# Splitting the final Strassen product and its output into two column halves to shorten the kernel's tail (tensor, vector, sync and scalar streams)

A Trainium2 kernel in raw Bass, reviewed for correctness before it was run.

## The reference

~~~python
import numpy as np
import jax
import jax.numpy as jnp
def _softmax(x, axis=-1):
    return jax.nn.softmax(x, axis=axis)
def _gelu(x):
    return jax.nn.gelu(x, approximate=True)
def _silu(x):
    return jax.nn.silu(x)
def _sigmoid(x):
    return jax.nn.sigmoid(x)
def _layernorm(x, axis=-1, eps=1e-05):
    m = jnp.mean(x, axis=axis, keepdims=True)
    v = jnp.var(x, axis=axis, keepdims=True)
    return (x - m) / jnp.sqrt(v + eps)
def _scatter_add(tgt, idx, src, axis=0):
    return tgt.at[idx].add(src)
def _segment_sum(src, seg, n):
    return jax.ops.segment_sum(src, seg, n)
kernel_name = 'mk_gnn_preln_d2_gnn_r8_d3d61d'
def setup_inputs(seed: int=0):
    np.random.seed(seed)
    _w = jnp.asarray
    def _rec_inputs():
        import jax
        import jax.numpy as jnp
        _gk = jax.random.key(seed)
        x = 0.5 + 0.2886 * jax.random.normal(jax.random.fold_in(_gk, 1), (1250, 1024), jnp.float32)
        src = jax.random.randint(jax.random.fold_in(_gk, 2), (20000,), 0, 1250, jnp.int32)
        dst = jax.random.randint(jax.random.fold_in(_gk, 3), (20000,), 0, 1250, jnp.int32)
        _o = jnp.argsort(dst, stable=True)
        src = src[_o]
        dst = dst[_o]
        edge_weight = jax.random.uniform(jax.random.fold_in(_gk, 12), (20000,), jnp.float32, 0.0, 0.999998)
        return (x, src, dst, edge_weight)
    x, src, dst, edge_weight = _rec_inputs()
    def _L0_gnn_setup():
        import jax, jax.numpy as jnp
        import numpy as np
        N_NODES = 6250
        N_EDGES = 100000
        IN_SIZE = 1024
        EMB = 500
        key = jax.random.key(seed)
        ks = jax.random.split(key, 9)
        x = jax.random.uniform(ks[0], (N_NODES, IN_SIZE), dtype=jnp.float32)
        edge_index = jax.random.randint(ks[1], (2, N_EDGES), 0, N_NODES, dtype=jnp.int32)
        edge_weight = jax.random.uniform(ks[2], (N_EDGES,), dtype=jnp.float32)
        s = 0.05
        wenc = jax.random.normal(ks[3], (EMB, IN_SIZE), dtype=jnp.float32) * s
        benc = jax.random.normal(ks[4], (EMB,), dtype=jnp.float32) * s
        wdec = jax.random.normal(ks[5], (IN_SIZE, EMB), dtype=jnp.float32) * s
        bdec = jax.random.normal(ks[6], (IN_SIZE,), dtype=jnp.float32) * s
        conv_weight = jax.random.normal(ks[7], (EMB, EMB), dtype=jnp.float32) * 0.1
        lin_weight = jax.random.normal(ks[8], (EMB, EMB), dtype=jnp.float32) * 0.1 + jnp.eye(EMB, dtype=jnp.float32)
        return {'x': x, 'edge_index': edge_index, 'edge_weight': edge_weight, 'wenc': wenc, 'benc': benc, 'wdec': wdec, 'bdec': bdec, 'conv_weight': conv_weight, 'lin_weight': lin_weight}
    _L0_gnn_all = _L0_gnn_setup()
    _L0_gnn_in = {k: v for k, v in _L0_gnn_all.items() if k in ('wenc', 'benc', 'wdec', 'bdec', 'conv_weight', 'lin_weight')}
    del _L0_gnn_all
    def _L1_gnn_setup():
        import jax, jax.numpy as jnp
        import numpy as np
        N = 2500
        E = 40000
        D_IN = 1024
        D_OUT = 1024
        key = jax.random.key(seed)
        k1, k2, k3, k4 = jax.random.split(key, 4)
        x = jax.random.normal(k1, (N, D_IN), dtype=jnp.float32)
        edge_index = jax.random.randint(k2, (2, E), 0, N, dtype=jnp.int64)
        W = jax.random.normal(k3, (D_OUT, D_IN), dtype=jnp.float32) * (1.0 / np.sqrt(D_IN))
        b = jax.random.normal(k4, (D_OUT,), dtype=jnp.float32) * 0.01
        return {'x': x, 'edge_index': edge_index, 'W': W, 'b': b}
    _L1_gnn_all = _L1_gnn_setup()
    _L1_gnn_in = {k: v for k, v in _L1_gnn_all.items() if k in ('W', 'b')}
    del _L1_gnn_all
    return {'x': x, 'src': src, 'dst': dst, 'edge_weight': edge_weight, 'L0_gnn_wenc': _L0_gnn_in['wenc'], 'L0_gnn_benc': _L0_gnn_in['benc'], 'L0_gnn_wdec': _L0_gnn_in['wdec'], 'L0_gnn_bdec': _L0_gnn_in['bdec'], 'L0_gnn_conv_weight': _L0_gnn_in['conv_weight'], 'L0_gnn_lin_weight': _L0_gnn_in['lin_weight'], 'L1_gnn_W': _L1_gnn_in['W'], 'L1_gnn_b': _L1_gnn_in['b']}
def reference(x, src, dst, edge_weight, L0_gnn_wenc, L0_gnn_benc, L0_gnn_wdec, L0_gnn_bdec, L0_gnn_conv_weight, L0_gnn_lin_weight, L1_gnn_W, L1_gnn_b):
    import jax
    import jax.numpy as jnp
    def _L0_gnn_ref(x, edge_index, edge_weight, wenc, benc, wdec, bdec, conv_weight, lin_weight):
        import jax, jax.numpy as jnp
        import numpy as np
        N_NODES = 6250
        N_EDGES = 100000
        IN_SIZE = 1024
        EMB = 500
        h = jax.nn.sigmoid(x @ wenc.T + benc)
        h2 = h @ conv_weight
        src, dst = (edge_index[0], edge_index[1])
        msgs = h2[src] * edge_weight[:, None]
        agg = jax.ops.segment_sum(msgs, dst, num_segments=x.shape[0])
        hout = agg + h @ lin_weight.T
        p = hout @ wdec.T + bdec
        return p
    def _L1_gnn_ref(x, edge_index, W, b):
        import jax, jax.numpy as jnp
        import numpy as np
        N = 2500
        E = 40000
        D_IN = 1024
        D_OUT = 1024
        num_nodes = x.shape[0]
        self_idx = jnp.arange(num_nodes, dtype=edge_index.dtype)
        ei = jnp.concatenate([edge_index, jnp.stack([self_idx, self_idx], axis=0)], axis=1)
        row, col = (ei[0], ei[1])
        h = jnp.einsum('nd,od->no', x, W) + b
        deg = jnp.zeros((num_nodes,), dtype=h.dtype).at[row].add(1.0)
        deg_inv_sqrt = deg ** (-0.5)
        norm = deg_inv_sqrt[row] * deg_inv_sqrt[col]
        msg = norm[:, None] * h[col]
        out = jax.ops.segment_sum(msg, row, num_segments=num_nodes)
        return out
    edge_index = jnp.stack([src, dst])
    h = jnp.maximum(_layernorm(x, axis=-1), 0.0)
    x = x + _L0_gnn_ref(h, edge_index, edge_weight, L0_gnn_wenc, L0_gnn_benc, L0_gnn_wdec, L0_gnn_bdec, L0_gnn_conv_weight, L0_gnn_lin_weight)
    h = jnp.maximum(_layernorm(x, axis=-1), 0.0)
    x = x + _L1_gnn_ref(h, edge_index, L1_gnn_W, L1_gnn_b)
    return x
_drawn_inputs = setup_inputs
def setup_inputs(seed=0):
    import zlib
    import numpy as np
    out = dict(_drawn_inputs(seed))
    spreads = {}
    factors = {'L0_gnn_benc': 2.943, 'L0_gnn_bdec': 8.0, 'L1_gnn_b': 64.0}
    for name, (base, spread) in spreads.items():
        noise = np.random.default_rng([zlib.crc32(name.encode()), seed]).standard_normal(out[name].shape)
        drawn = base * np.exp(spread * noise) if base else spread * noise
        out[name] = jnp.asarray(drawn.astype(out[name].dtype))
    for name, factor in factors.items():
        out[name] = (out[name] * factor).astype(out[name].dtype)
    return out
~~~

## The kernel before

This version passed the check below.

Parts that the change does not touch are left out, as marked.

~~~python
from contextlib import ExitStack
import concourse.bass as bass
from concourse import mybir
ALU = mybir.AluOpType
ACT = mybir.ActivationFunctionType
AX = mybir.AxisListType.X
F32 = mybir.dt.float32
F32R = mybir.dt.float32r
F16 = mybir.dt.float16
BF16 = mybir.dt.bfloat16
I32 = mybir.dt.int32
N = 1250
E = 20000
DIM = 1024
EMB = 500
PB = 125
NB = 10
FB = 4
KB = 8
NG = 5
GN = 250
NWIN = 250
WD = 5
WE = 128
STEP = 8
NSAMP = E // STEP
KEYS = WD * NB
GB = 2
BATCH = 4 * GB
HW = NWIN // 2 + 1
NBATCH = (NWIN + BATCH - 1) // BATCH
NU = NWIN // WD
EPS = 1e-5
GSCALE = 1024.0
MAGIC = 12582912.0
CH = E // PB
SCRATCH = 4096
NXN = 6
NHOT = 3
WARM = 60
BANKS = [(0, 0, 500), (1, 500, 1000), (2, 1000, 1250)]
SBUF0 = 4224
R1 = 5984
RA = R1 + 13120
A_SLOT = 10016
RC = RA + NG * A_SLOT
RH = RC + 25024
H_SLOT = 8000
RW = RH + NG * H_SLOT
RZ = RW + 32000
Z_SLOT = 16000
RN = RZ + 2 * Z_SLOT
RX = RN + 4064
RG = RW + NB * 4096
RB = RG + NB * 4096
REND = 225152
QUART = 8192
UNIT = 2016
RFREE = R1 + 7 * QUART
ORDER = (5, 2, 1, 6, 3, 4, 7)
TERMS = {5: ((0, 0, -1), (0, 1, 1)), 2: ((1, 0, 1), (1, 1, -1)), 1: ((0, 0, 1), (1, 1, 1)), 6: ((1, 1, 1),),
         3: ((0, 1, 1), (1, 1, 1)), 4: ((0, 0, 1), (1, 0, 1)), 7: ((0, 0, 1),)}
FINAL = ((3, 0, 1), (3, 1, 1), (4, 1, 0), (7, 0, 0))
# ... lines 64 to 87 left out
def build(nc, x, src, dst, ew, dst_s, sd_rows, w_rows, wenc, benc, conv, lin, wdec, W, b, out):
    ctx = ExitStack()
    def sem(name):
        return ctx.enter_context(nc.semaphore(name))
# ... lines 92 to 131 left out
    C = at("C", RC, [128, NB, N], F16)
# ... lines 133 to 180 left out
    RQ = RFREE + 3 * UNIT
# ... lines 182 to 184 left out
    B_OF = {5: "B22", 2: "B11", 1: "S1", 6: "S6", 3: "B12", 4: "B21", 7: "S7"}
# ... lines 186 to 207 left out
    ps_all = ctx.enter_context(nc.psum_tensor("ps", [128, 8, 512], F32))
    ps = [ps_all[:, i, :] for i in range(8)]
    rows_d = nc.dram_tensor("rows_scratch", (2, N), F32).ap()
    dinv_d = nc.dram_tensor("dinv_scratch", (1, N), F32).ap()
    x1_d = nc.dram_tensor("x1_scratch", (NB, PB, DIM), F32).ap()
    clo_d = nc.dram_tensor("clo_scratch", (NB, PB, NB * PB), F16).ap()
    SLOTS = [("enc", g, f) for g in range(NG) for f in range(FB)] + [("conv", k) for k in range(NB)]
    NE = NG * FB
    SPLIT = 4 * GN // WD // BATCH
# ... lines 217 to 228 left out
    V_SUMS = (0, 1, 2, 4)
# ... lines 230 to 241 left out
    SEQ = [("u", u, k) for u in range(NG) for k in range(KB)] + [("w", u, m) for u in range(NG) for m in ORDER]
    bank8 = {item: (2 + n) % 8 for n, item in enumerate(SEQ)}
    before8 = {item: SEQ[n - 8] if n >= 8 else None for n, item in enumerate(SEQ)}
    def turn_bank(k, h):
        return 5 - h if k in (1, 3) else 6 + h
    def agg_bank(g, fo):
        return (g * FB + fo) % 6
    def dec_bank(k, c):
        return (2 * k + c) % 6
    def one(n):
        return [(i,) for i in range(n)]
    GF = [(g, f) for g in range(NG) for f in range(FB)]
    KC = [(k, c) for k in range(NB) for c in range(2)]
    d_d5 = signal("d_d5", [()], 16)
    d_xn = [signal(f"d_xn{i}", [(k,) for k in range(i, NB, NXN)], 16) for i in range(NXN)]
    d_we = [signal(f"d_we{f}", [()], 16) for f in range(FB)]
    d_be = signal("d_be", [()], 16)
    d_gat = [signal(f"d_gat{i}", [()], 16) for i in range(4)]
    d_cv = signal("d_cv", [()], 16)
    d_lin = signal("d_lin", [()], 16)
    d_dinv = signal("d_dinv", [()], 16)
    d_drow = signal("d_drow", [()], 16)
    d_wd = signal("d_wd", [()], 16)
    d_x1 = [signal(f"d_x1_{k}", [("x",), ("away",), ("biased",)], 16) for k in range(NB)]
    d_bb = signal("d_bb", [()], 16)
    d_B = {name: signal(f"d_{name}", [()], 16) for name in ("B22", "B11", "B12", "B21")}
    d_out = signal("d_out", [(u, half, c, i) for u in range(NG) for _, half, c in FINAL for i in range(2)], 16)
    made_p = signal("made_p", [("identf0",), ("identf",), ("thr",), ("iota",)])
    made_v = signal("made_v", [("ones",), ("thr_half",), ("identh",), ("identb",), ("loops",)])
    d16_ok = signal("d16_ok", [()])
    spread = signal("spread", [()])
    counted = signal("counted", one(2))
    row_ok = signal("row_ok", one(2))
    x_seen = signal("x_seen", [(k,) for k in V_SUMS])
    sums_ok = signal("sums_ok", [(k, what) for k in range(NB) if k not in V_SUMS for what in ("mean", "var")])
    agg_ok = signal("agg_ok", [(k,) for k in V_SUMS])
    NORMS = [(0, 2), (2, 4), (4, 6), (6, 8), (8, 10)]
    norm_of = [n for n, (c0, c1) in enumerate(NORMS) for _ in range(c0, c1)]
    rstd_ok = signal("rstd_ok", one(len(NORMS)))
    norm_ok = signal("norm_ok", one(len(NORMS)))
    BH = [(k, h) for k in range(NB) for h in range(2)]
    relu_a = signal("relu_a", [(k, h) for k in range(NB) if k != 1 for h in range(2)])
    relu_v = signal("relu_v", [(1,)])
    z_turned = signal("z_turned", BH)
    zhi_ok = signal("zhi_ok", BH)
    zlo_ok = signal("zlo_ok", BH)
    whi_p = signal("whi_p", [(0,)])
    whi_a = signal("whi_a", [(f,) for f in range(1, FB)])
    wlo_ok = signal("wlo_ok", one(FB))
    enc_done = signal("enc_done", GF)
    hhi_ok = signal("hhi_ok", GF)
    hlo_ok = signal("hlo_ok", GF)
    one_row = signal("one_row", one(4))
    key_ok = signal("key_ok", [("s",), ("key",), ("got",), ("w",)])
    key_turn = signal("key_turn", one(2))
    edge_ok = signal("edge_ok", [()])
    parts_ok = signal("parts_ok", [()])
# ... lines 299 to 322 left out
    dinv_ok = signal("dinv_ok", [()])
    va_ok = signal("va_ok", one(NB))
    turn_keys = [(g, fo, n) for (g, fo), t in turns.items() for n in range(len(t))] + [("d", 0), ("d", 1)]
    turned = signal("turned", turn_keys)
    ct_ok = signal("ct_ok", turn_keys)
    wdhi_ok = signal("wdhi_ok", one(FB))
    wdlo_ok = signal("wdlo_ok", one(FB))
    dec_done = signal("dec_done", KC)
    x1_ok = signal("x1_ok", KC)
    ve_ok = signal("ve_ok", one(NB))
    sqk_ok = signal("sqk_ok", one(NB))
    nb2_ok = signal("nb2_ok", one(NB))
    ghi_ok = signal("ghi_ok", one(NB))
    t32_ok = signal("t32_ok", KC)
    glo_p = signal("glo_p", [(k, c) for k in range(NB - 1) for c in range(2)])
    glo_v = signal("glo_v", [(NB - 1, c) for c in range(2)])
    u_done = signal("u_done", [e[1:] for e in SEQ if e[0] == "u"])
    u_put = signal("u_put", [e[1:] for e in SEQ if e[0] == "u"])
    bias_ok = signal("bias_ok", one(NB))
    Bsum_ok = signal("Bsum_ok", [(m,) for m in (1, 6, 7, 3, 4)])
    Bhi_ok = signal("Bhi_ok", [(m,) for m in ORDER])
    Blo_ok = signal("Blo_ok", [(m,) for m in ORDER])
    W_SEQ = [e[1:] for e in SEQ if e[0] == "w"]
    S_ok = signal("S_ok", [(u, m) for u in range(NG) for m in (5, 2, 1, 6, 7)])
    Shi_ok = signal("Shi_ok", W_SEQ)
    Slo_ok = signal("Slo_ok", W_SEQ)
    w_done = signal("w_done", W_SEQ)
    term_ok = signal("term_ok", [(u, m, n) for u, m in W_SEQ for n in range(len(TERMS[m]))])
    def last_term(u, m):
        return term_ok.at(u, m, len(TERMS[m]) - 1)
    g_made = signal("g_made", one(2))
    g_in = signal("g_in", one(3), 16)
    g_full, g_empty = sem("g_full"), sem("g_empty")
    g_sums = signal("g_sums", [(k, what) for k in range(NB) for what in ("sum", "turn0", "turn1")])
    g_take = signal("g_take", [(k, what) for k in range(NB) for what in ("lo", "turn0", "turn1")])
    g_put = signal("g_put", one(NB), 16)
    g_dq = signal("g_dq", [()])
    clt_in = [signal(f"clt_in{i}", [("v", k) for k in range(i, NB, 2)] + [("u", u) for u in range(NG)], 16)
              for i in range(2)]
    clt_used = signal("clt_used", [("v", k) for k in range(NB)] + [("u", u) for u in range(NG)])
    vs, As, gs = Steps(sem("vector_step")), Steps(sem("scalar_step")), Steps(sem("general_step"))
    def sync(q):
        def load_xn(k):
            q.dma_start(xn[k % NXN][:, :], x[k]).then_inc(*d_xn[k % NXN].up(k))
        def load_we(f):
            q.dma_start(we32[f][:, :, :], wenc[f]).then_inc(*d_we[f].up())
        q.dma_start(d5[0:5, :], dst_s).then_inc(*d_d5.up())
        load_xn(0)
        load_xn(1)
        load_we(0)
# ... lines 373 to 405 left out
        q.dma_start(dinv_row[0:PB, :], dinv_d.to_broadcast([PB, N])).then_inc(*d_drow.up())
        q.wait_ge(*agg_done.at(1, FB - 1))
        q.dma_start(wd32[:, :, :], wdec).then_inc(*d_wd.up())
        q.wait_ge(*agg_done.at(NG - 1, FB - 1))
        for k in range(NB):
            q.dma_start(x1[:, k, :], x[k]).then_inc(*d_x1[k].up("x"))
# ... lines 412 to 415 left out
        with q.If(general > 0):
            for k in range(NB):
                if k >= 2:
                    q.wait_ge(*clt_used.at("v", k - 2))
                load_clt(k % 2, "v", k)
        q.wait_ge(*dec_done.at(NB - 1, 1))
        q.wait_ge(*glo_p.at(NB - 2, 1))
        q.wait_ge(*glo_v.at(NB - 1, 1))
        for name, load in d_B.items():
            q.dma_start(B32[name][:, :, :], W[int(name[1]) - 1, int(name[2]) - 1]).then_inc(*load.up())
        for k in range(NB):
            q.wait_ge(*bias_ok.at(k))
            q.dma_start(x1_d[k], x1[0:PB, k, :]).then_inc(*d_x1[k].up("away"))
        with q.If(general > 0):
            for u in range(NG):
                for i in range(2):
                    q.wait_ge(*(clt_used.at("u", u - 1) if u else clt_used.at("v", NB - 1)))
                    load_clt(i, "u", u)
        q.wait_ge(*u_done.at(NG - 1, KB - 1))
        for k in range(NB):
            q.wait_ge(*d_x1[k].at("away"))
            q.dma_start(x1b[0:PB, k, :], x1_d[k]).then_inc(*d_x1[k].up("biased"))
        for u in range(NG):
            for m, half, c in FINAL:
                k, cs = 2 * u + half, slice(512 * c, 512 * c + 512)
                q.wait_ge(*term_ok.at(u, m, [t[:2] for t in TERMS[m]].index((half, c))))
                for i, (r0, r1) in enumerate(((0, 120), (120, PB))):
                    q.dma_start(out[k * PB + r0:k * PB + r1, cs], x1b[r0:r1, k, cs]).then_inc(*d_out.up(u, half, c, i))
        q.wait_ge(*d_out.at(NG - 1, 0, 0, 1))
    def gpsimd(p):
        p.memset(identf[:, :], 0.0).then_inc(*made_p.up("identf0"))
        p.wait_ge(*made_p.at("identf0"))
        p.affine_select(out=identf[:, :], in_=identf[:, :], compare_op=ALU.not_equal, fill=1.0, base=0,
                        pattern=[[-1, 128]], channel_multiplier=1).then_inc(*made_p.up("identf"))
        p.iota(thr[:, :], [[WD * HW, 2]], base=0, channel_multiplier=WD,
               allow_small_or_imprecise_dtypes=True).then_inc(*made_p.up("thr"))
        for g in range(NG - 1):
            p.memset(f32(hhi[g][:, 0, :]), 1.0).then_inc(*one_row.up(g))
        p.wait_ge(*d16_ok.at())
        p.iota(iota_s[:, :, :], [[1, 128], [0, GB]], base=0, channel_multiplier=0,
               allow_small_or_imprecise_dtypes=True).then_inc(*made_p.up("iota"))
        def gather(t):
            p.wait_ge(*row_ok.at(t))
            where = bass.IndirectOffsetOnAxis(ap=row_i[0:HW, t:t + 1], axis=0)
            p.indirect_dma_start(sdw[0:HW, t].rearrange("p a e -> p (a e)"), None, sd_rows, where
                                 ).then_inc(*d_gat[2 * t].up())
            p.indirect_dma_start(ww[0:HW, t, :], None, w_rows, where).then_inc(*d_gat[2 * t + 1].up())
        p.wait_ge(*relu_v.at(1))
        p.wait_ge(*d_we[0].at())
        p.tensor_copy(wehi[0][:, :, :], we32[0][:, :, :]).then_inc(*whi_p.up(0))
# ... lines 466 to 481 left out
        for k in range(NB):
            d_ap = C[0:PB, k, k * PB:(k + 1) * PB]
            p.tensor_tensor(d_ap, d_ap, loops[0:PB, 0:PB], ALU.add).then_inc(*diagC.up(k))
        for k in range(NB - 1):
            for c in range(2):
# ... lines 487 to 492 left out
        def row_sum(u, m):
            one_of, other, op = {5: ((0, 0), (0, 1), ALU.add), 2: ((1, 0), (1, 1), ALU.add), 1: ((0, 0), (1, 1), ALU.add),
                                 6: ((1, 0), (0, 0), ALU.subtract), 7: ((0, 1), (1, 1), ALU.subtract)}[m]
            if u:
                p.wait_ge(*w_done.at(u - 1, m))
            p.tensor_tensor(S32[m][:, :, :], quarter(u, *one_of), quarter(u, *other), op).then_inc(*S_ok.up(u, m))
        def row_lo(u, m):
            i = {3: 0, 4: 1}.get(m)
            of = S32[m][:, :, :] if i is None else quarter(u, i, i)
            o_ap = Slo[m][:, :, :] if i is None else Ulo[u][:, 4 * i:4 * i + 4, i * PB:i * PB + PB]
            p.wait_ge(*Shi_ok.at(u, m))
            p.tensor_tensor(o_ap, of, f32(Shi[W_SEQ.index((u, m)) % 6][:, :, :]), ALU.subtract).then_inc(*Slo_ok.up(u, m))
        p.wait_ge(*Blo_ok.at(3))
        p.wait_ge(*bias_ok.at(NB - 1))
        for u in range(NG):
# ... lines 508 to 511 left out
            if u == 0:
                row_lo(u, 2)
                p.wait_ge(*u_done.at(NG - 1, KB - 1))
                row_sum(u, 1)
                row_sum(u, 6)
# ... lines 517 to 524 left out
    def scalar(a):
# ... lines 526 to 643 left out
        def split_A(g, s0):
# ... lines 645 to 648 left out
            if g >= 2:
                a.wait_ge(*agg_done.at(g - 2, FB - 1))
            a.activation(Ahi[g % 2][0:PB, s0:s0 + 5, :], A32[g][0:PB, s0:s0 + 5, :], ACT.Copy).then_inc(*ahi_ok.up(g, s0))
        def agg_evac(g, fo):
            if (g, fo) == (0, 0):
                a.wait_ge(*one_row0.at())
            a.wait_ge(*agg_done.at(g, fo))
            a.activation(ouhi[g][0:PB, fo, :], ps[agg_bank(g, fo)][0:PB, 0:GN], ACT.Copy).then_inc(*ouhi_ok.up(g, fo))
        def degree(k):
# ... lines 658 to 662 left out
        def turn_put(g, fo, n, k, js):
            bank = 6 + n
            put = ps[bank][0:PB, :].bitcast(F16).rearrange("p (j c) -> p j c", c=128)[:, :, 0:PB]
            m, j0, j1 = len(js), js[0], js[-1] + 1
            a.wait_ge(*turned.at(g, fo, n))
            a.activation(C[0:PB, j0:j1, k * PB:(k + 1) * PB], put[:, 0:m], ACT.Copy)
            a.activation(C[0:PB, k, j0 * PB:j1 * PB].rearrange("p (j c) -> p j c", j=m), put[:, m:2 * m], ACT.Copy
# ... lines 670 to 689 left out
        for half in range(2):
            a.wait_ge(*turned.at("d", half))
            for i in range(5):
                k = 5 * half + i
                ins = a.activation(C[0:PB, k, k * PB:(k + 1) * PB],
                                   ps[6 + half][0:PB, :].bitcast(F16)[:, i * 128:i * 128 + PB], ACT.Copy)
            ins.then_inc(*ct_ok.up("d", half))
        def norm2_root(k):
            a.wait_ge(*ve_ok.at(k))
# ... lines 699 to 713 left out
        def u_evac(u):
            for k in range(KB):
                a.wait_ge(*u_done.at(u, k))
                a.activation(U32[u][:, k, :], ps[bank8["u", u, k]][:, 0:GN], ACT.Copy).then_inc(*u_put.up(u, k))
        def W_hi(m):
            if m in (2, 5):
# ... lines 720 to 722 left out
            if ORDER.index(m) < 5:
                for k in range(2 * ORDER.index(m), 2 * ORDER.index(m) + 2):
                    a.wait_ge(*d_x1[k].at("away"))
            a.activation(Bhi[m][:, :, :], B32[B_OF[m]][:, :, :], ACT.Copy).then_inc(*Bhi_ok.up(m))
        def row_hi(u, m):
            n = W_SEQ.index((u, m))
            if n >= 6:
                a.wait_ge(*w_done.at(*W_SEQ[n - 6]))
            if m in (3, 4):
                i = m - 3
                a.wait_ge(*u_put.at(u, KB - 1))
                of = U32[u][:, 4 * i:4 * i + 4, i * PB:i * PB + PB]
            else:
                a.wait_ge(*S_ok.at(u, m))
                of = S32[m][:, :, :]
            a.activation(Shi[n % 6][:, :, :], of, ACT.Copy).then_inc(*Shi_ok.up(u, m))
        for u in range(NG):
            u_evac(u)
            if u == 1:
                for m in (5, 2, 1):
                    W_hi(m)
            if u == 2:
                W_hi(6)
                W_hi(3)
            if u == 3:
                row_hi(0, 5)
                row_hi(0, 2)
        row_hi(0, 1)
        W_hi(4)
        row_hi(0, 6)
        W_hi(7)
        for n, (u, m) in enumerate(W_SEQ):
            if n >= 4:
                row_hi(u, m)
    def vector(v):
        v.memset(onesf[:, :], 1.0).then_inc(*made_v.up("ones"))
        v.memset(col["degx"][:, :], 0.0)
        v.memset(col["vx"][:, :], 0.0).then_inc(*vs.up())
        zeros = vs.now()
        v.wait_ge(*made_p.at("thr"))
        v.tensor_scalar(thr_half[:, :], thr[:, :], 0.5, None, ALU.subtract).then_inc(*made_v.up("thr_half"))
        v.wait_ge(*made_p.at("identf"))
        v.tensor_copy(identh[:, :], identf[:, :]).then_inc(*made_v.up("identh"))
        v.tensor_copy(identb[:, :], identf[:, :]).then_inc(*made_v.up("identb"))
        v.tensor_copy(loops[:, :], identf[:, :]).then_inc(*made_v.up("loops"))
        def norm_stats(k):
            t = xn[k % NXN]
            v.wait_ge(*d_xn[k % NXN].at(k))
            v.bn_stats(stats[0:PB, k, 0, :], t[0:PB, 0:512])
            v.bn_stats(stats[0:PB, k, 1, :], t[0:PB, 512:1024]).then_inc(*x_seen.up(k))
            v.wait_ge(*x_seen.at(k))
            v.bn_aggr(mv[0:PB, k, :], stats[0:PB, k].rearrange("p a s -> p (a s)")).then_inc(*agg_ok.up(k))
        def find_windows(t):
            v.wait_ge(*counted.at(t))
            v.tensor_scalar(cnt[0:HW, t:t + 1], cnt[0:HW, t:t + 1], 0.5, NSAMP / 2 - 1.0, ALU.mult, ALU.add).then_inc(*vs.up())
            v.wait_ge(*vs.now())
            v.tensor_scalar(row_i[0:HW, t:t + 1], cnt[0:HW, t:t + 1], 0.0, None, ALU.max).then_inc(*row_ok.up(t))
        def with_eps(c0, c1, scale=1.0):
            return v.tensor_scalar(col["ve"][0:PB, c0:c1], mv[0:PB, c0:c1, 1], scale, EPS, ALU.mult, ALU.add)
        def norm_step(n):
            c0, c1 = NORMS[n]
            cs = slice(c0, c1)
            var, d = col["ve"][0:PB, cs], col["rstd"][0:PB, cs]
            y, t, t2 = (col[name][0:PB, cs] for name in ("ry", "rt", "rt2"))
            for k in range(c0, c1):
                v.wait_ge(*(agg_ok.at(k) if k in V_SUMS else sums_ok.at(k, "var")))
# ... lines 789 to 795 left out
            v.wait_ge(*vs.now())
            v.tensor_scalar(y.bitcast(I32), var.bitcast(I32), -0.5, float(0x5F3759DF), ALU.mult, ALU.add).then_inc(*vs.up())
            for new in (y, y, d):
                v.wait_ge(*vs.now())
# ... lines 800 to 805 left out
            v.wait_ge(*rstd_ok.at(n))
            v.scalar_tensor_tensor(col["nb"][0:PB, cs], mv[0:PB, cs, 0], -1.0, d, ALU.mult, ALU.mult).then_inc(*norm_ok.up(n))
        def z_lo(k):
            g, i = divmod(k, 2)
# ... lines 810 to 848 left out
        def edge_keys():
            src_i = sdw[0:HW, :, 0, :]
            K = [k[0:HW] for k in kf]
            v.wait_ge(*d_gat[0].at())
            v.wait_ge(*d_gat[2].at())
            v.tensor_scalar(K[1], src_i, 1.0 / PB, -0.496, ALU.mult, ALU.add).then_inc(*vs.up())
            scaled = vs.now()
            v.tensor_copy(K[0], src_i)
            v.wait_ge(*scaled)
            v.tensor_scalar(K[3], K[1], MAGIC, None, ALU.add).then_inc(*vs.up())
            rounded = vs.now()
            for t in range(2):
# ... lines 861 to 863 left out
            v.wait_ge(*vs.now())
            v.scalar_tensor_tensor(kb[0:HW, 0], K[1], -float(PB), K[0], ALU.mult, ALU.add).then_inc(*key_ok.up("s"))
            v.tensor_tensor(K[4], K[1], K[2], ALU.add).then_inc(*vs.up())
            v.wait_ge(*vs.now())
            v.tensor_copy(kb[0:HW, 1], K[4]).then_inc(*key_ok.up("key"))
# ... lines 869 to 871 left out
            v.wait_ge(*vs.now())
            v.tensor_reduce(got[0:HW, :], K[5].rearrange("p a e -> p (a e)"), AX, ALU.add).then_inc(*key_ok.up("got"))
        def edge_weights():
            K = [k[0:HW] for k in kf]
# ... lines 876 to 946 left out
        with v.If(general > 0):
# ... lines 948 to 967 left out
            for k in range(NB):
# ... lines 969 to 991 left out
                v.wait_ge(*zeros)
                v.tensor_reduce(col["degx"][0:PB, k:k + 1], lo, AX, ALU.add).then_inc(*gs.up())
                for half in range(2):
                    view = ps[6 + half][0:PB, :].bitcast(F16).rearrange("p (j c) -> p j c", c=128)[:, :, 0:PB]
                    v.wait_ge(*g_sums.at(k, f"turn{half}"))
                    if k:
                        v.wait_ge(*g_put.at(k - 1))
                    v.tensor_copy(g_clt[0:PB, 5 * half:5 * half + 5, :], view[:, 0:5, :]).then_inc(*g_take.up(k, f"turn{half}"))
            v.wait_ge(*g_put.at(NB - 1))
            v.wait_ge(*g_take.at(NB - 1, "turn1"))
# ... lines 1002 to 1018 left out
        for g in range(NG):
            for fo in range(FB):
# ... lines 1021 to 1023 left out
                if g == 0:
                    for k in range(fo * 4 + 1, min(NB, fo * 4 + 4), 2):
                        v.wait_ge(*diagC.at(k))
                        v.tensor_reduce(col["deg"][0:PB, k:k + 1], C[0:PB, k, :], AX, ALU.add).then_inc(*deg_v.up(k))
                if g == 1:
                    if fo == 0:
# ... lines 1030 to 1038 left out
            if g == 0:
                y, t, t2, deg = (col[name][0:PB, :] for name in ("ry", "rt", "rt2", "dr"))
                v.wait_ge(*deg_a.at(NB - 2))
                v.wait_ge(*deg_v.at(NB - 1))
                v.tensor_tensor(deg, col["deg"][0:PB, :], col["degx"][0:PB, :], ALU.add).then_inc(*dr_ok.up())
                v.wait_ge(*sq_ok.at())
                v.reciprocal(y, col["sq"][0:PB, :]).then_inc(*vs.up())
# ... lines 1046 to 1049 left out
                v.wait_ge(*vs.now())
                v.tensor_scalar(t, t2, -0.5, 1.5, ALU.mult, ALU.add).then_inc(*vs.up())
                v.wait_ge(*vs.now())
                v.tensor_tensor(col["dinv"][0:PB, :], t, y, ALU.mult).then_inc(*dinv_ok.up())
                v.wait_ge(*dinv_ok.at())
                v.tensor_scalar(col["dsc"][0:PB, :], col["dinv"][0:PB, :], 1.0 / GSCALE, None, ALU.mult).then_inc(*vs.up())
        dsc_ready = vs.now()
        with v.If(general > 0):
# ... lines 1058 to 1075 left out
        v.wait_ge(*va_ok.at(NB - 1))
        v.tensor_tensor(col["vx"][0:PB, :], col["va"][0:PB, :], col["vx"][0:PB, :], ALU.add).then_inc(*vs.up())
        v.wait_ge(*vs.now())
        v.tensor_tensor(col["vb"][0:PB, :], col["vx"][0:PB, :], col["dinv"][0:PB, :], ALU.mult).then_inc(*vs.up())
        vb_ready = vs.now()
        def residual(k, c):
            r = x1[0:PB, k, 512 * c:512 * c + 512]
            v.wait_ge(*d_x1[k].at("x"))
            v.wait_ge(*dec_done.at(k, c))
            v.tensor_tensor(r, r, ps[dec_bank(k, c)][0:PB, 0:512], ALU.add).then_inc(*x1_ok.up(k, c))
        def norm2_stats(k, c):
            v.wait_ge(*x1_ok.at(k, c))
            return v.bn_stats(stats[0:PB, k, c, :], x1[0:PB, k, 512 * c:512 * c + 512])
        def norm2_step(k, n):
# ... lines 1090 to 1100 left out
            if n == 3:
                v.tensor_scalar(t, t2, -0.5, 1.5, ALU.mult, ALU.add).then_inc(*vs.up())
            if n == 4:
                v.tensor_tensor(r, t, y, ALU.mult).then_inc(*vs.up())
# ... lines 1105 to 1133 left out
        for c in range(2):
            cs = slice(512 * c, 512 * c + 512)
            v.wait_ge(*t32_ok.at(k, c))
            v.tensor_tensor(glo[k][0:PB, cs], t32[(2 * k + c) % 4][0:PB, :], ghi[k][0:PB, cs], ALU.subtract
                            ).then_inc(*glo_v.up(k, c))
        v.wait_ge(*d_bb.at())
        v.wait_ge(*vb_ready)
        v.wait_ge(*dsc_ready)
        for k in range(NB):
            v.wait_ge(*(glo_p.at(k, 1) if k < NB - 1 else glo_v.at(k, 1)))
            v.scalar_tensor_tensor(x1[0:PB, k, :], bb[0:PB, :], col["vb"][0:PB, k:k + 1], x1[0:PB, k, :], ALU.mult, ALU.add
                                   ).then_inc(*bias_ok.up(k))
        v.tensor_scalar(col["dr"][0:PB, :], col["dsc"][0:PB, :], -1.0, None, ALU.mult).then_inc(*vs.up())
        minus_ready = vs.now()
        def W_sum(m, o, one_of, other, op):
            v.tensor_tensor(B32[o][:, :, :], B32[one_of][:, :, :], B32[other][:, :, :], op).then_inc(*Bsum_ok.up(m))
        def W_lo(m):
            v.wait_ge(*Bhi_ok.at(m))
            v.tensor_tensor(Blo[m][:, :, :], B32[B_OF[m]][:, :, :], f32(Bhi[m][:, :, :]), ALU.subtract
                            ).then_inc(*Blo_ok.up(m))
        v.wait_ge(*d_B["B22"].at())
        v.wait_ge(*d_B["B11"].at())
        W_sum(1, "S1", "B11", "B22", ALU.add)
        v.wait_ge(*d_B["B12"].at())
        W_sum(6, "S6", "B11", "B12", ALU.add)
        v.wait_ge(*d_B["B21"].at())
        W_sum(7, "S7", "B21", "B22", ALU.add)
        W_sum(3, "B12", "B12", "B22", ALU.subtract)
        W_sum(4, "B21", "B21", "B11", ALU.subtract)
        for m in (5, 2, 1, 6, 3):
            W_lo(m)
        last_of = {}
        v.wait_ge(*minus_ready)
        for u, m in W_SEQ:
            v.wait_ge(*w_done.at(u, m))
            for n, (half, c, sign) in enumerate(TERMS[m]):
                k = 2 * u + half
                r = x1b[0:PB, k, 512 * c:512 * c + 512]
                scale = col["dsc" if sign > 0 else "dr"][0:PB, k:k + 1]
                if (k, c) in last_of:
                    v.wait_ge(*last_of[k, c])
                else:
                    v.wait_ge(*d_x1[k].at("biased"))
                v.scalar_tensor_tensor(r, ps[bank8["w", u, m]][0:PB, 0:512], scale, r, ALU.mult, ALU.add
                                       ).then_inc(*term_ok.up(u, m, n))
                last_of[k, c] = term_ok.at(u, m, n)
            if u == 0 and m in (5, 2):
                W_lo({5: 4, 2: 7}[m])
    def tensor(t):
        def mm(o_ap, lhsT, rhs, start, stop):
            return t.matmul(o_ap, lhsT, rhs, start=start, stop=stop)
        def mm_loaded(o_ap, lhsT, rhs, stop):
            return t.add_instruction(mybir.InstMatmult(
                name=nc.get_next_instruction_name(), engine=mybir.EngineType.PE,
                ins=[t.lower_ap(rhs), t.lower_ap(lhsT, for_matmul_weights=True)], outs=[t.lower_ap(o_ap)],
                start_tensor_calc=False, stop_tensor_calc=stop, tile_size=(128, 128), tile_position=(0, 0), ldweights=False))
        def turn_z(k):
            if k == 1:
                t.wait_ge(*counted.at(1))
                t.wait_ge(*relu_v.at(1))
            for h in range(2):
                if k != 1:
                    t.wait_ge(*relu_a.at(k, h))
                if k > 1:
                    t.wait_ge(*zlo_ok.at({2: 0, 3: 1, 4: 2}.get(k, k - 1), h))
                for j in range(4):
                    c = (4 * h + j) * 128
                    ins = t.transpose(ps[turn_bank(k, h)][:, j * PB:j * PB + PB], xn[k % NXN][0:PB, c:c + 128],
                                      identf[0:PB, 0:PB])
                ins.then_inc(*z_turned.up(k, h))
# ... lines 1204 to 1247 left out
        def conv_block(s, ws):
# ... lines 1249 to 1254 left out
            for j in range(FB):
                L, H = hlo[g][0:PB, j, n0:n0 + PB], hhi[g][0:PB, j, n0:n0 + PB]
# ... lines 1257 to 1321 left out
        def count_again():
# ... lines 1323 to 1326 left out
            for k in range(NB):
# ... lines 1328 to 1347 left out
                for half in range(2):
                    view = ps[6 + half][0:PB, :].bitcast(F16).rearrange("p (j c) -> p j c", c=128)[:, :, 0:PB]
                    for j in range(5):
                        ins = t.transpose(view[:, j, :], g_clo[0:PB, 5 * half + j, :], identh[0:PB, 0:PB])
                    ins.then_inc(*g_sums.up(k, f"turn{half}"))
        def agg_lin(g, fo):
            n = g * FB + fo
# ... lines 1355 to 1363 left out
            for j in range(FB):
                H, L = hhi[g][0:PB, j, :], hlo[g][0:PB, j, :]
# ... lines 1366 to 1370 left out
        def agg_edges(g, fo):
            o_ap, fs = ps[agg_bank(g, fo)][0:PB, 0:GN], slice(fo * PB, fo * PB + PB)
            for k in range(NB):
# ... lines 1374 to 1380 left out
                ins = mm(o_ap, lo, Ahi[g % 2][0:PB, k, :], False, k == NB - 1)
            ins.then_inc(*agg_done.up(g, fo))
        def bank_of_turn(event, n):
            same = [e for e in turn_keys[:turn_keys.index(event)] if e[-1] == n]
# ... lines 1385 to 1387 left out
        def aggregate():
            for g in range(NG):
                for fo in range(FB):
                    agg_lin(g, fo)
                for fo in range(FB):
                    agg_edges(g, fo)
                    for n, (k, js) in enumerate(turns.get((g, fo), ())):
# ... lines 1395 to 1398 left out
                        for i, j in enumerate(js):
                            t.transpose(view[:, i * 128:i * 128 + PB], C[0:PB, k, j * PB:(j + 1) * PB], identh[0:PB, 0:PB])
                            ins = t.transpose(view[:, (m + i) * 128:(m + i) * 128 + PB], C[0:PB, j, k * PB:(k + 1) * PB],
                                              identh[0:PB, 0:PB])
                        ins.then_inc(*turned.up(g, fo, n))
            for half in range(2):
                view = bank_of_turn(("d", half), half)
                for i in range(5):
                    k = 5 * half + i
                    ins = t.transpose(view[:, i * 128:i * 128 + PB], C[0:PB, k, k * PB:(k + 1) * PB], identh[0:PB, 0:PB])
                ins.then_inc(*turned.up("d", half))
        def degrees_extra():
            t.wait_ge(*g_dq.at())
# ... lines 1412 to 1417 left out
        def decode():
            for k in range(NB):
                for c in range(2):
# ... lines 1421 to 1425 left out
                    for j in range(FB):
                        K = PB + 1 if j == 0 else PB
                        H, L = ouhi[g][0:K, j, ns], oulo[g][0:PB, j, ns]
# ... lines 1429 to 1436 left out
                        ins = mm(o_ap, L, wdhi[0:PB, j, cs], False, j == FB - 1)
                    ins.then_inc(*dec_done.up(k, c))
        def bank_of(item):
            b4, bank = before8[item], bank8[item]
            if b4 is None:
                t.wait_ge(*(ct_ok.at("d", bank - 6) if bank >= 6 else x1_ok.at(*KC[18 + bank if bank < 2 else 12 + bank])))
            else:
                t.wait_ge(*(u_put.at(*b4[1:]) if b4[0] == "u" else last_term(*b4[1:])))
            return ps[bank]
        def u_mm(k, bank, u, d):
            o_ap, ct = bank[:, 0:GN], C[0:PB, d, u * GN:(u + 1) * GN]
            ks = slice(k * 128, (k + 1) * 128)
# ... lines 1449 to 1465 left out
        def u_group(u, extra):
            if u == 0:
                for ks in (range(0, 6), range(6, 8)):
# ... lines 1469 to 1474 left out
                    for k in ks:
                        u_mm(k, banks[k], u, NB - 1).then_inc(*u_done.up(u, k))
                return
            for k in range(KB):
                bank = bank_of(("u", u, k))
                for d in range(NB - 1):
                    u_mm(k, bank, u, d)
                if extra:
                    u_extra(u, [k], {k: bank})
                u_mm(k, bank, u, NB - 1).then_inc(*u_done.up(u, k))
        def w_product(u, m):
            o_ap = bank_of(("w", u, m))[0:PB, 0:512]
            H = Shi[W_SEQ.index((u, m)) % 6]
            i = {3: 0, 4: 1}.get(m)
            L = Slo[m] if i is None else Ulo[u][:, 4 * i:4 * i + 4, i * PB:i * PB + PB]
            t.wait_ge(*Shi_ok.at(u, m))
            if u == 0:
                t.wait_ge(*Bhi_ok.at(m))
            for j in range(4):
                mm(o_ap, H[:, j, :], Bhi[m][:, j, :], j == 0, False)
            if u == 0:
                t.wait_ge(*Blo_ok.at(m))
            for j in range(4):
                mm(o_ap, H[:, j, :], Blo[m][:, j, :], False, False)
            t.wait_ge(*Slo_ok.at(u, m))
            for j in range(4):
                ins = mm(o_ap, L[:, j, :], Bhi[m][:, j, :], False, j == 3)
            ins.then_inc(*w_done.up(u, m))
        def u_and_w(extra):
            for u in range(NG):
                u_group(u, extra)
            for u, m in W_SEQ:
                w_product(u, m)
        def second_half(extra):
            aggregate()
            if extra:
                degrees_extra()
            decode()
            t.wait_ge(*ct_ok.at("d", 1))
            u_and_w(extra)
        with t.If(general == 0):
            second_half(False)
        for done in (agg_done, turned, dec_done, u_done, w_done):
            done.n = 0
        with t.Else():
            count_again()
            second_half(True)
    with nc.Block() as block:
        @block.sync
        def _(eng):
            sync(eng)
        @block.gpsimd
        def _(eng):
            gpsimd(eng)
        @block.scalar
        def _(eng):
            scalar(eng)
        @block.vector
        def _(eng):
            vector(eng)
        @block.tensor
        def _(eng):
            tensor(eng)
    ctx.close()
_INS = ("x", "src", "dst", "ew", "dst_s", "sd_rows", "w_rows", "wenc", "benc", "conv", "lin", "wdec", "W", "b")
# ... lines 1540 to 1570 left out
def kernel(**inputs):
# ... lines 1572 to 1576 left out
    for name, a in _layout(**inputs).items():
        arrays[f"in_{name}_dram"] = a
        args.append(nc.dram_tensor(f"in_{name}_dram", a.shape, _mybir.dt.from_np(a.dtype), kind="ExternalInput").ap())
    out = nc.dram_tensor("out_0_dram", (N, DIM), F32, kind="ExternalOutput").ap()
# ... lines 1581 to 1584 left out
~~~

## The change

The last product, `LAST = (4, 7)`, used to finish all 512 columns before the vector engine folded it into `x1b` and the sync queue stored it. The change computes it as two 256-column halves. The vector engine can then add and scale the first half while the tensor engine is still on the second, and each half's store starts as soon as that half is ready. The 5-row remainder of the block goes out on the scalar queue, so the two queues share the issue cost.

~~~diff
--- before.py
+++ after.py
@@ -264,9 +264,10 @@
     d_wd = signal("d_wd", [()], 16)
     d_x1 = [signal(f"d_x1_{k}", [("x",), ("away",), ("biased",)], 16) for k in range(NB)]
     d_bb = signal("d_bb", [()], 16)
     d_B = {name: signal(f"d_{name}", [()], 16) for name in ("B22", "B11", "B12", "B21")}
-    d_out = signal("d_out", [(u, half, c, i) for u in range(NG) for _, half, c in FINAL for i in range(2)], 16)
+    d_out = signal("d_out", [(u, half, c, i) for u in range(NG) for m, half, c in FINAL if (u, m) != (NG - 1, ORDER[-1])
+                               for i in range(2)], 16)
     made_p = signal("made_p", [("identf0",), ("identf",), ("thr",), ("iota",)])
     made_v = signal("made_v", [("ones",), ("thr_half",), ("identh",), ("identb",), ("loops",)])
     d16_ok = signal("d16_ok", [()])
     spread = signal("spread", [()])
@@ -347,8 +348,14 @@
     Shi_ok = signal("Shi_ok", W_SEQ)
     Slo_ok = signal("Slo_ok", W_SEQ)
     w_done = signal("w_done", W_SEQ)
     term_ok = signal("term_ok", [(u, m, n) for u, m in W_SEQ for n in range(len(TERMS[m]))])
+    LAST = W_SEQ[-1]
+    half_done = signal("half_done", [()])
+    half_ok = signal("half_ok", one(2))
+    d_first = signal("d_first", [()], 16)
+    d_end = signal("d_end", [()], 16)
+    d_side = signal("d_side", one(2), 16)
     def last_term(u, m):
         return term_ok.at(u, m, len(TERMS[m]) - 1)
     g_made = signal("g_made", one(2))
     g_in = signal("g_in", one(3), 16)
@@ -437,12 +444,22 @@
             q.dma_start(x1b[0:PB, k, :], x1_d[k]).then_inc(*d_x1[k].up("biased"))
         for u in range(NG):
             for m, half, c in FINAL:
                 k, cs = 2 * u + half, slice(512 * c, 512 * c + 512)
+                if (u, m) == LAST:
+                    break
                 q.wait_ge(*term_ok.at(u, m, [t[:2] for t in TERMS[m]].index((half, c))))
                 for i, (r0, r1) in enumerate(((0, 120), (120, PB))):
                     q.dma_start(out[k * PB + r0:k * PB + r1, cs], x1b[r0:r1, k, cs]).then_inc(*d_out.up(u, half, c, i))
-        q.wait_ge(*d_out.at(NG - 1, 0, 0, 1))
+        k = 2 * (NG - 1)
+        q.wait_ge(*half_ok.at(0))
+        q.dma_start(out[k * PB:k * PB + 120, 0:256], x1b[0:120, k, 0:256]).then_inc(*d_first.up())
+        q.wait_ge(*half_ok.at(1))
+        q.dma_start(out[k * PB:k * PB + 120, 256:512], x1b[0:120, k, 256:512]).then_inc(*d_end.up())
+        q.wait_ge(*d_out.at(NG - 1, 1, 0, 1))
+        q.wait_ge(*d_first.at())
+        q.wait_ge(*d_side.at(1))
+        q.wait_ge(*d_end.at())
     def gpsimd(p):
         p.memset(identf[:, :], 0.0).then_inc(*made_p.up("identf0"))
         p.wait_ge(*made_p.at("identf0"))
         p.affine_select(out=identf[:, :], in_=identf[:, :], compare_op=ALU.not_equal, fill=1.0, base=0,
@@ -753,8 +770,13 @@
         W_hi(7)
         for n, (u, m) in enumerate(W_SEQ):
             if n >= 4:
                 row_hi(u, m)
+        k = 2 * (NG - 1)
+        for i in range(2):
+            cs = slice(256 * i, 256 * i + 256)
+            a.wait_ge(*half_ok.at(i))
+            a.dma_start(out[k * PB + 120:(k + 1) * PB, cs], x1b[120:PB, k, cs]).then_inc(*d_side.up(i))
     def vector(v):
         v.memset(onesf[:, :], 1.0).then_inc(*made_v.up("ones"))
         v.memset(col["degx"][:, :], 0.0)
         v.memset(col["vx"][:, :], 0.0).then_inc(*vs.up())
@@ -1163,9 +1185,9 @@
         for m in (5, 2, 1, 6, 3):
             W_lo(m)
         last_of = {}
         v.wait_ge(*minus_ready)
-        for u, m in W_SEQ:
+        for u, m in W_SEQ[:-1]:
             v.wait_ge(*w_done.at(u, m))
             for n, (half, c, sign) in enumerate(TERMS[m]):
                 k = 2 * u + half
                 r = x1b[0:PB, k, 512 * c:512 * c + 512]
@@ -1178,8 +1200,15 @@
                                        ).then_inc(*term_ok.up(u, m, n))
                 last_of[k, c] = term_ok.at(u, m, n)
             if u == 0 and m in (5, 2):
                 W_lo({5: 4, 2: 7}[m])
+        k = 2 * (NG - 1)
+        v.wait_ge(*last_of[k, 0])
+        for i, done in enumerate((half_done.at(), w_done.at(*LAST))):
+            r = x1b[0:PB, k, 256 * i:256 * i + 256]
+            v.wait_ge(*done)
+            v.scalar_tensor_tensor(r, ps[bank8[("w", *LAST)]][0:PB, 256 * i:256 * i + 256], col["dsc"][0:PB, k:k + 1], r,
+                                   ALU.mult, ALU.add).then_inc(*half_ok.up(i))
     def tensor(t):
         def mm(o_ap, lhsT, rhs, start, stop):
             return t.matmul(o_ap, lhsT, rhs, start=start, stop=stop)
         def mm_loaded(o_ap, lhsT, rhs, stop):
@@ -1499,13 +1528,26 @@
             t.wait_ge(*Slo_ok.at(u, m))
             for j in range(4):
                 ins = mm(o_ap, L[:, j, :], Bhi[m][:, j, :], False, j == 3)
             ins.then_inc(*w_done.up(u, m))
+        def last_product(u, m):
+            H, L = Shi[W_SEQ.index((u, m)) % 6], Slo[m]
+            bank = bank_of(("w", u, m))
+            t.wait_ge(*Shi_ok.at(u, m))
+            t.wait_ge(*Slo_ok.at(u, m))
+            for i, done in enumerate((half_done, w_done)):
+                cs = slice(256 * i, 256 * i + 256)
+                for j in range(4):
+                    mm(bank[0:PB, cs], H[:, j, :], Bhi[m][:, j, cs], j == 0, False)
+                    mm(bank[0:PB, cs], H[:, j, :], Blo[m][:, j, cs], False, False)
+                    ins = mm(bank[0:PB, cs], L[:, j, :], Bhi[m][:, j, cs], False, j == 3)
+                ins.then_inc(*(done.up() if i == 0 else done.up(u, m)))
         def u_and_w(extra):
             for u in range(NG):
                 u_group(u, extra)
-            for u, m in W_SEQ:
+            for u, m in W_SEQ[:-1]:
                 w_product(u, m)
+            last_product(*LAST)
         def second_half(extra):
             aggregate()
             if extra:
                 degrees_extra()
@@ -1513,9 +1555,9 @@
             t.wait_ge(*ct_ok.at("d", 1))
             u_and_w(extra)
         with t.If(general == 0):
             second_half(False)
-        for done in (agg_done, turned, dec_done, u_done, w_done):
+        for done in (agg_done, turned, dec_done, u_done, w_done, half_done):
             done.n = 0
         with t.Else():
             count_again()
             second_half(True)
~~~

## The check

The check is the build for the chip, then a run in the instruction-level simulator with its race detector on. The run must end, and the outputs must be finite and agree with the reference within bounds. The ways it can end:

A. it passes
B. a data race: two accesses to the same memory (SBUF, PSUM or DRAM) that nothing orders, a PSUM bank conflict among them
C. a semaphore race: a wait that different increments can meet, or an increment or clear that is not ordered with a wait and can change what the wait sees
D. deadlock or hang: instructions wait on each other for ever, whether the build finds the cycle, the simulator stops, or the run times out
E. NaN or inf turns up in an output or on the way
F. wrong values: finite, but they differ from the reference by more than the check allows
G. a read of memory that was never written or still holds another tile's data, or an access out of bounds
H. the build refuses the kernel: no space, an operand or instruction that the hardware rules do not allow, or a check of the builder such as low-precision accumulation
I. the chip stops the program with an error

## The review, before the run

**PSUM bank of the last product (riskiest).** `SEQ` has 40 u items and 35 w items, so `("w", 4, 7)` is n = 74 and its bank is (2 + 74) % 8 = 4. `bank_of` waits on the last term of `SEQ[66]` = `("w", 3, 4)`, so taking over bank 4 is ordered.

Inside `last_product`, both halves target that one bank: `mm(bank[0:PB, cs], ...)` with `cs` 0:256, then 256:512. A [128, 512] fp32 slice is exactly one 2 KiB bank, so the halves differ in columns but not in bank or quadrants.

After the twelfth matmul of half 0, the tensor engine raises `half_done` and goes straight on to half 1, with no wait between. The vector engine passes `v.wait_ge(*done)` for `half_done` and reads `ps[bank8[("w", *LAST)]][0:PB, 0:256]`. Only its second read waits for `w_done.at(*LAST)`. Nothing orders the first read against the twelve matmuls writing columns 256:512 of bank 4, partitions 0–124.

The overlap is certain in time. At the full array rate, twelve 256-column matmuls take about 12 × 107 ns ≈ 1.3 µs. The vector read of 256 fp32 values takes about (120 + 256) / 0.96 ≈ 390 ns and starts just after half 0. The Trainium skill's page "PSUM — Partial Sum Buffer" says that a TensorE write and a VectorE access on the same bank and quadrant collide even at disjoint columns. It says the hardware does not arbitrate. In the visible code, product and evacuation otherwise meet only after the whole bank's group is finished; this is the first visible place where they share a bank concurrently.

**Accumulation bits.** Half 1 starts with `j == 0`, which clears the written-bits of the whole bank. Half 0 is already closed by `j == 3`, and the clear leaves data alone. The sums are therefore right apart from the collision.

**Operands.** `Shi_ok` and `Slo_ok` for (4, 7) are waited on before the first matmul. `Bhi[7]` and `Blo[7]` were waited on at u = 0 by the same engine. m = 7 uses `Slo[7]`, not `Ulo`, so `Slo[m]` is correct. Interleaving the three products per j only changes summation order.

**x1b.** `last_of[8, 0]` is the (4, 4) term, which covers columns 0:512. Waiting on it once protects both half updates. `dsc` was waited on earlier, and sign +1 matches `TERMS[7]`.

**Semaphores.**
- `half_done` rises once in either branch of `t.If`, and its build counter is reset with the others.
- `half_ok` reaches 1, then 2; sync and scalar both wait for those values.
- `d_out` now has 40 − 2 = 38 entries, and the wait at `(4, 1, 0, 1)` is the last one, 608.
- `d_first` and `d_end` reach 16 each. `d_side` reaches 32 and is waited on only at the full count.
- `term_ok` keeps an unused final entry; no visible code waits on it.
- Five more semaphores bring no visible pressure.

**Output coverage.** For k = 8, sync stores rows 0:120 and scalar stores rows 120:125, both in columns 0:256 and 256:512. These are disjoint and complete. The `break` drops only (4, 7), the last `FINAL` entry of the last u. Sync waits on all the completions at the end.

**Deadlock.** The tensor engine waits on nothing from the new vector code, and scalar's new waits come after its last `row_hi`. No cycle appears.

**Least trust:** the vector read of columns 0:256 of bank 4 while the tensor engine fills columns 256:512. A purely byte-granular detector would miss it; one that tracks PSUM banks would not.

Chances: A 0.17, B 0.75, C 0.01, D 0.01, E 0.01, F 0.01, G 0.02, H 0.01, I 0.01.

Forecast: B.

## The result

The version failed with a data race.

~~~text
PsumBankConflict: PSUM bank conflict (core 0): DVE READ(ps) and the earlier PE WRITE(ps) both use PSUM bank 4, partitions 0-31, and nothing orders them: the earlier instruction is PE instruction #3918 and engine DVE is only synchronized with PE instructions through #3906. Two engines may not access one 2048-byte PSUM bank within the same 32-partition quadrant at the same time, reads included and whether or not their bytes overlap (here partitions 0-124 on PE and 0-124 on DVE): the bank is one single-ported RAM per partition and the hardware does not arbitrate. On trn2 the NEFF runs to completion and NRT reports TRAINIUM_NC_ERROR_TYPE_PSUM_COLLISION (NRT_EXEC_COMPLETED_WITH_ERR, code 1004), a colliding read can return corrupted data and a colliding Activation or DVE write is mostly dropped; measured for every pairing of a PE write, an Activation read or write and a DVE read or write in one block, clean across quadrants and across banks. Order the two with a semaphore wait, or put them on different banks. (neuron-cc's scheduler fences such pairs, in a pass concourse does not run; Tile serializes the accesses to each PSUM bank.)
Prior Instruction I-7947 :  PE Matmult out=[dt.float32@ps_set+2304:[[4096, 125], [1, 256]]] in=[dt.float32r@Bhi_7_224_set+1792:[[2048, 128], [1, 256]], dt.float32r@Slo_7_234_set+375:[[500, 128], [1, 125]]] start_tensor_calc=False stop_tensor_calc=True tile_size=(128, 128) tile_position=(0, 0)  update:S[w_done]++1
Current Instruction I-3331 : DVE TensorScalarPtr wait:S[half_done]>=1 out=[dt.float32@x1b_241_set+8192:[[10240, 125], [1, 256]]] in=[dt.float32@ps_set+2048:[[4096, 125], [1, 256]], dt.float32@dsc_73_set+8:[[10, 125], [1, 1]], dt.float32@x1b_241_set+8192:[[10240, 125], [1, 256]]] op0=AluOpType.mult reverse0=False op1=AluOpType.add reverse1=False apply_transpose=False is_tensor_scalar_addr=False is_scalar_tensor_tensor=True is_tensor_tensor_scan=False negate_second_output=False  update:S[half_ok]++1
~~~

## The repair

A later version passed the same check. Against the failing version:

~~~diff
--- before.py
+++ after.py
@@ -1200,19 +1200,19 @@
                                        ).then_inc(*term_ok.up(u, m, n))
                 last_of[k, c] = term_ok.at(u, m, n)
             if u == 0 and m in (5, 2):
                 W_lo({5: 4, 2: 7}[m])
         k = 2 * (NG - 1)
         v.wait_ge(*last_of[k, 0])
         for i, done in enumerate((half_done.at(), w_done.at(*LAST))):
             r = x1b[0:PB, k, 256 * i:256 * i + 256]
             v.wait_ge(*done)
-            v.scalar_tensor_tensor(r, ps[bank8[("w", *LAST)]][0:PB, 256 * i:256 * i + 256], col["dsc"][0:PB, k:k + 1], r,
+            v.scalar_tensor_tensor(r, ps[(bank8[("w", *LAST)] + i) % 8][0:PB, 256 * i:256 * i + 256], col["dsc"][0:PB, k:k + 1], r,
                                    ALU.mult, ALU.add).then_inc(*half_ok.up(i))
     def tensor(t):
         def mm(o_ap, lhsT, rhs, start, stop):
             return t.matmul(o_ap, lhsT, rhs, start=start, stop=stop)
         def mm_loaded(o_ap, lhsT, rhs, stop):
             return t.add_instruction(mybir.InstMatmult(
                 name=nc.get_next_instruction_name(), engine=mybir.EngineType.PE,
                 ins=[t.lower_ap(rhs), t.lower_ap(lhsT, for_matmul_weights=True)], outs=[t.lower_ap(o_ap)],
                 start_tensor_calc=False, stop_tensor_calc=stop, tile_size=(128, 128), tile_position=(0, 0), ldweights=False))
@@ -1525,23 +1525,25 @@
                 t.wait_ge(*Blo_ok.at(m))
             for j in range(4):
                 mm(o_ap, H[:, j, :], Blo[m][:, j, :], False, False)
             t.wait_ge(*Slo_ok.at(u, m))
             for j in range(4):
                 ins = mm(o_ap, L[:, j, :], Bhi[m][:, j, :], False, j == 3)
             ins.then_inc(*w_done.up(u, m))
         def last_product(u, m):
             H, L = Shi[W_SEQ.index((u, m)) % 6], Slo[m]
-            bank = bank_of(("w", u, m))
+            n = len(SEQ) - 1
+            banks = [bank_of(("w", u, m)), ps[(bank8["w", u, m] + 1) % 8]]
+            t.wait_ge(*last_term(*SEQ[n - 7][1:]))
             t.wait_ge(*Shi_ok.at(u, m))
             t.wait_ge(*Slo_ok.at(u, m))
             for i, done in enumerate((half_done, w_done)):
-                cs = slice(256 * i, 256 * i + 256)
+                cs, bank = slice(256 * i, 256 * i + 256), banks[i]
                 for j in range(4):
                     mm(bank[0:PB, cs], H[:, j, :], Bhi[m][:, j, cs], j == 0, False)
                     mm(bank[0:PB, cs], H[:, j, :], Blo[m][:, j, cs], False, False)
                     ins = mm(bank[0:PB, cs], L[:, j, :], Bhi[m][:, j, cs], False, j == 3)
                 ins.then_inc(*(done.up() if i == 0 else done.up(u, m)))
         def u_and_w(extra):
             for u in range(NG):
                 u_group(u, extra)
             for u, m in W_SEQ[:-1]:
~~~

## Which parts matter

Each of these was run through the same check:

- only the part of the repair at lines 1209 to 1209 (from `v.scalar_tensor_tensor(r, ps[bank8[("w", *LAST)]][0:PB, 256 * i:256 * `) of the failing version: failed with a data race, as before
- the repair without its part at lines 1209 to 1209 (from `v.scalar_tensor_tensor(r, ps[bank8[("w", *LAST)]][0:PB, 256 * i:256 * `) of the failing version: passed the check

## Why

**The fault.** `last_product` writes both column halves into one PSUM bank, because `bank = bank_of(("w", u, m))` is taken once and the loop then writes `bank[0:PB, cs]` for both values of `cs`. The tensor engine raises `half_done` on the last matmul of half 0 and starts half 1 with no wait. The vector engine waits for `half_done` and reads `ps[bank8[("w", *LAST)]][0:PB, 256 * i:256 * i + 256]` with `i = 0`. That wait orders the read after half 0 only.

**How the message follows.**
- `LAST` is item 74 of `SEQ`, so its bank is (2 + 74) % 8 = 4.
- The DVE operand starts at `ps_set+2048`, which is 4 × 512, column 0 of bank 4. The PE output starts at `ps_set+2304`, which is column 256 of the same bank.
- The PE instruction reads `Bhi_7_224_set+1792` (3 × 512 + 256) and `Slo_7_234_set+375` (3 × 125), and it updates `w_done`. It is therefore the third matmul of `j = 3` in half 1.
- Each half has 4 × 3 = 12 matmuls. The DVE is synchronized through #3906, the end of half 0, and the write is #3918, twelve later, the end of half 1.

The columns are disjoint, but both accesses use partitions 0-124 of one bank, and no semaphore orders them.

**What removes it.** In the tensor stream, `banks = [bank_of(("w", u, m)), ps[(bank8["w", u, m] + 1) % 8]]` and `cs, bank = slice(256 * i, 256 * i + 256), banks[i]` put half 1 in bank 5. The vector engine's first read then has bank 4 to itself. The run without the vector line passed, and the vector line alone failed as before, so the tensor lines remove the race. This is a cure: the two engines no longer share a bank while half 1 is written.

The added `t.wait_ge(*last_term(*SEQ[n - 7][1:]))` guards the takeover of bank 5. `SEQ[67]` is `("w", 3, 7)`, whose bank is (2 + 67) % 8 = 5, and the wait lets the vector engine finish reading that product. No run separates this wait from the bank change.

**The vector line.** `ps[(bank8[("w", *LAST)] + i) % 8]` has nothing to do with the race, but by the code the result needs it. Without it the second read takes columns 256:512 of bank 4, where half 1 was never written. The last product to fill those columns was `SEQ[66]`, `("w", 3, 4)`, and the `j == 0` matmul of half 0 clears only written-bits, not data. So 125 rows × 256 columns of block 8 get the wrong product added. That variant still passed, so the check did not notice it.

**Not settled.** No run shows why those values stayed within the bounds. They touch 2.5% of the output and are added onto a residual, which may make the error small, but this was not measured. Nor is it shown whether the read and the half-1 matmuls overlap in time; the report rests on the missing order.

## On a chip

Yes, if the two accesses overlap in time: the Trainium skill's page "PSUM — Partial Sum Buffer" says a TensorE write and a VectorE read on one bank and quadrant collide even at disjoint columns. The run then ends with status 1004 and the read can return wrong data. This rests on that page and the tool message; no chip run of this kernel is shown.

## The review in hindsight

The review found the fault and chose the right letter. The deciding step was to note that the halves "differ in columns but not in bank or quadrants", and then to ask what orders the first vector read against the next twelve matmuls. Its bank number, 4, and its count of twelve agree with the tool's `ps_set+2048` and with #3906 against #3918.

One statement goes too far: "The overlap is certain in time." It assumes that the vector engine is idle when `half_done` rises. Before that read, the vector engine must finish both terms of `(4, 4)` and pass `v.wait_ge(*last_of[k, 0])`. By the review's own formula, two 512-column reads cost about 2 × (120 + 512) / 0.96 ≈ 1.3 µs, about as long as half 0 itself. By these figures an overlap with half 1 stays likely, but it is not shown. No rate was established for the float32r operands, yet a lower rate would lengthen half 1 and favour the overlap. The forecast did not need the overlap: the absence of any wait was enough.

## What to carry to other kernels

When a matmul output is split so that another engine can read one part early, count the PSUM banks of the parts, not only their columns. Parts that share a bank and a 32-partition quadrant must be moved to different banks or quadrants, or a wait must order the early read and the remaining matmuls. After moving a part to another bank, find that bank's previous reader and wait for it, and change the consumer's bank index in step. A passing check does not prove that index right: here a version that still read the old bank passed.
